# A change to a kernel

A Trainium2 kernel in Tile for eight cores. Each change is traced through the code before it is run; then its result is given, and at the end why.

## The inputs

From the reference program:

~~~python
kernel_name = 'mk_prb_d1_jaxref_r8_ec6bf3'
_drawn_inputs = setup_float32
def setup_float32(seed: int=0):
    np.random.seed(seed)
    _w = jnp.asarray
    def _L0_attn_setup():
        import jax, jax.numpy as jnp
        import numpy as np
        import math
        EMB = 128
        HEADS = 16
        B, S = (2, 256)
        key = jax.random.key(0)
        k_x, k_wq, k_bq, k_wu, k_bu = jax.random.split(key, 5)
        lim = 1.0 / math.sqrt(EMB)
        x = jax.random.normal(k_x, (B, S, EMB), dtype=jnp.float32)
        wq = jax.random.uniform(k_wq, (EMB, EMB), jnp.float32, -lim, lim)
        bq = jax.random.uniform(k_bq, (EMB,), jnp.float32, -lim, lim)
        wu = jax.random.uniform(k_wu, (EMB, EMB), jnp.float32, -lim, lim)
        bu = jax.random.uniform(k_bu, (EMB,), jnp.float32, -lim, lim)
        return {'x': x, 'wq': wq, 'bq': bq, 'wu': wu, 'bu': bu}
    _L0_attn_in = _L0_attn_setup()
    def _L0_ffn_setup():
        import jax, jax.numpy as jnp
        import numpy as np
        D_IN, D_HID = (128, 512)
        def _ternary(key, shape):
            return jax.random.randint(key, shape, -1, 2).astype(jnp.float32)
        def _tlin(x, w, s):
            return jnp.einsum('bsi,oi->bso', x, w) * s
        key = jax.random.key(0)
        ks = jax.random.split(key, 12)
        inv = lambda fan: 1.0 / np.sqrt(fan).astype(np.float32)
        return {'x': jax.random.normal(ks[0], (4, 256, D_IN), dtype=jnp.float32), 'w1_w': _ternary(ks[1], (D_HID, D_IN)), 'w1_s': jax.random.uniform(ks[2], (D_HID,), dtype=jnp.float32) * inv(D_IN), 'w2_w': _ternary(ks[3], (D_HID, D_IN)), 'w2_s': jax.random.uniform(ks[4], (D_HID,), dtype=jnp.float32) * inv(D_IN), 'h1_w': _ternary(ks[5], (D_HID, D_HID)), 'h1_s': jax.random.uniform(ks[6], (D_HID,), dtype=jnp.float32) * inv(D_HID), 'h2_w': _ternary(ks[7], (D_HID, D_HID)), 'h2_s': jax.random.uniform(ks[8], (D_HID,), dtype=jnp.float32) * inv(D_HID), 'w3_w': _ternary(ks[9], (D_IN, D_HID)), 'w3_s': jax.random.uniform(ks[10], (D_IN,), dtype=jnp.float32) * inv(D_HID)}
    _L0_ffn_in = _L0_ffn_setup()
    _d = {'L0_attn_x': _L0_attn_in['x'], 'L0_attn_wq': _L0_attn_in['wq'], 'L0_attn_bq': _L0_attn_in['bq'], 'L0_attn_wu': _L0_attn_in['wu'], 'L0_attn_bu': _L0_attn_in['bu'], 'L0_ffn_w1_w': _L0_ffn_in['w1_w'], 'L0_ffn_w1_s': _L0_ffn_in['w1_s'], 'L0_ffn_w2_w': _L0_ffn_in['w2_w'], 'L0_ffn_w2_s': _L0_ffn_in['w2_s'], 'L0_ffn_h1_w': _L0_ffn_in['h1_w'], 'L0_ffn_h1_s': _L0_ffn_in['h1_s'], 'L0_ffn_h2_w': _L0_ffn_in['h2_w'], 'L0_ffn_h2_s': _L0_ffn_in['h2_s'], 'L0_ffn_w3_w': _L0_ffn_in['w3_w'], 'L0_ffn_w3_s': _L0_ffn_in['w3_s']}
    _x0 = _d['L0_attn_x']
    _d['L0_attn_x'] = jax.random.normal(jax.random.fold_in(jax.random.key(0), 1), (32, 256, 128), dtype=_x0.dtype)
    del _x0
    return _d
def setup_float32(seed=0):
    import zlib
    import numpy as np
    out = dict(_drawn_inputs(seed))
    spreads = {}
    factors = {}
    for name, (base, spread) in spreads.items():
        noise = np.random.default_rng([zlib.crc32(name.encode()), seed]).standard_normal(out[name].shape)
        drawn = base * np.exp(spread * noise) if base else spread * noise
        out[name] = jnp.asarray(drawn.astype(out[name].dtype))
    for name, factor in factors.items():
        out[name] = (out[name] * factor).astype(out[name].dtype)
    return out
def setup_inputs():
    return {k: jnp.asarray(v).astype(jnp.bfloat16) for k, v in setup_float32(0).items()}
~~~

## The kernel

This version passes the check below.

~~~python
from contextlib import ExitStack
from concourse import mybir
from concourse.masks import make_identity
from concourse.replica_groups import get_cc_xor_peer_info
F32 = mybir.dt.float32
BF = mybir.dt.bfloat16
AF = mybir.ActivationFunctionType
OP = mybir.AluOpType
AX = mybir.AxisListType
ET = mybir.EngineType
def input_shard_spec():
    return {"L0_attn_x": (("core_a", "core_b", "hbm"), None, None)}
def kernel(tc, ins, outs):
    with ExitStack() as st:
        _body(tc, ins, outs, st)
def _body(tc, ins, outs, st):
    nc = tc.nc
    out = outs[0]
    x_d = ins["L0_attn_x"]
    sb = st.enter_context(tc.sbuf_pool(name="sb", bufs=1))
    pp = st.enter_context(tc.sbuf_pool(name="pp", bufs=3))
    early = st.enter_context(ExitStack())
    psS = early.enter_context(tc.psum_pool(name="psS", bufs=3))
    psM = early.enter_context(tc.psum_pool(name="psM", bufs=2))
    st.enter_context(tc.manual_schedule(engines={ET.PE, ET.Activation, ET.DVE, ET.SP, ET.Pool}))
    def sbt(name, shape, dt=BF):
        return sb.tile(shape, dt, name=name)
    def big():
        return psS.tile([128, 2, 512], F32, name="S")
    def bank():
        return psM.tile([128, 512], F32, name="M")
    cur = [None]
    evac = []
    def flush():
        for f in evac:
            f()
        evac.clear()
    def slot(first=False):
        if first or cur[0] is None:
            flush()
            cur[0] = bank()
            return cur[0][:, 0:256]
        return cur[0][:, 256:512]
    xs = sbt("xs", [128, 4, 2, 128])
    xv = x_d.rearrange("b (p a) e -> p b a e", a=2)
    nc.sync.dma_start(out=xs[:, 0:2], in_=xv[:, 0:2])
    nc.scalar.dma_start(out=xs[:, 2:4], in_=xv[:, 2:4])
    zz = sbt("zz", [128, 512])
    nc.vector.memset(zz[:], 0.0)
    bq4 = sbt("bq4", [128, 16])
    nc.vector.memset(bq4[:], 0.0)
    eps = sbt("eps", [128, 1], F32)
    nc.vector.memset(eps[:], 1e-5)
    scr = sbt("scr", [128, 2], F32)
    nc.scalar.activation(out=scr[:, 0:1], in_=eps[:], func=AF.Sqrt)
    wqz = sbt("wqz", [128, 16, 32])
    nc.vector.memset(wqz[:], 0.0)
    wqn = sbt("wqn", [128, 128])
    nc.scalar.dma_start(out=wqn[:], in_=ins["L0_attn_wq"][:, :])
    def tload(name, kc, n):
        t = sbt(name + "_t", [128, kc, n])
        for ci in range(kc):
            nc.sync.dma_start_transpose(out=t[:, ci, :], in_=ins[name][:, 128 * ci:128 * ci + 128])
        return t
    def bload(name, n):
        t = sbt(name + "_b", [128, n])
        nc.sync.dma_start(out=t[:], in_=ins[name].rearrange("(o e) -> o e", o=1).to_broadcast([128, n]))
        return t
    w1b = bload("L0_ffn_w1_s", 512)
    w1r = tload("L0_ffn_w1_w", 1, 512)
    w2b = bload("L0_ffn_w2_s", 512)
    w2r = tload("L0_ffn_w2_w", 1, 512)
    h1b = bload("L0_ffn_h1_s", 512)
    h1r = tload("L0_ffn_h1_w", 4, 512)
    bub = bload("L0_attn_bu", 128)
    wun = sbt("wun", [128, 128])
    nc.sync.dma_start(out=wun[:], in_=ins["L0_attn_wu"][:, :])
    h2b = bload("L0_ffn_h2_s", 512)
    h2r = tload("L0_ffn_h2_w", 4, 512)
    s3b = bload("L0_ffn_w3_s", 128)
    w3r = tload("L0_ffn_w3_w", 4, 128)
    ident = sbt("ident", [128, 128])
    make_identity(nc, ident[:])
    I32 = sbt("I32", [128, 4, 8])
    nc.gpsimd.tensor_copy(I32[:], ident[:].rearrange("p (x q) -> p x q", x=4)[:, :, 0:8])
    bqT = ins["L0_attn_bq"].rearrange("(j d) -> d j", d=8)
    for r in range(4):
        nc.gpsimd.dma_start(out=bq4[32 * r:32 * r + 8, :], in_=bqT)
    w1T = sbt("w1T", [128, 1, 512])
    w2T = sbt("w2T", [128, 1, 512])
    h1T = sbt("h1T", [128, 4, 512])
    h2T = sbt("h2T", [128, 4, 512])
    w3T = sbt("w3T", [128, 4, 128])
    def wscale(o, i, b, ci):
        nc.gpsimd.tensor_tensor(out=o[:, ci], in0=i[:, ci], in1=b[:], op=OP.mult)
    wt = big()
    def warm(n):
        for _ in range(n):
            nc.tensor.matmul(wt[:, 0, :], lhsT=zz[:, 0:128], rhs=zz[:], start=True, stop=True, skip_group_check=True)
    st6 = sbt("st6", [128, 8, 6], F32)
    mv = sbt("mv", [128, 8, 2], F32)
    sd = sbt("sd", [128, 8], F32)
    rstd = sbt("rstd", [128, 8], F32)
    xn = sbt("xn", [128, 8, 128])
    xT = sbt("xT", [128, 1024])
    def stats(i):
        nc.vector.bn_stats(out=st6[:, i, :], in_=xs[:, i // 2, i % 2, :])
    def aggr(hf):
        for i in range(4 * hf, 4 * hf + 4):
            nc.vector.bn_aggr(out=mv[:, i, :], in_=st6[:, i, :])
    def rs(hf):
        s4 = slice(4 * hf, 4 * hf + 4)
        nc.vector.reciprocal(out=rstd[:, s4], in_=sd[:, s4])
    def sq(hf):
        s4 = slice(4 * hf, 4 * hf + 4)
        nc.scalar.activation(out=sd[:, s4], in_=mv[:, s4, 1], func=AF.Sqrt, bias=eps[:, 0:1])
    def nrm_v(i):
        nc.vector.tensor_scalar(out=xn[:, i, :], in0=xs[:, i // 2, i % 2, :], scalar1=mv[:, i, 0:1],
                                scalar2=rstd[:, i:i + 1], op0=OP.subtract, op1=OP.mult)
    def nrm_p(i):
        nc.gpsimd.tensor_scalar(out=xn[:, i, :], in0=xs[:, i // 2, i % 2, :], scalar1=mv[:, i, 0:1],
                                scalar2=rstd[:, i:i + 1], op0=OP.subtract, op1=OP.mult)
    def tr_mm(tv, srcs):
        for q, sr in enumerate(srcs):
            nc.tensor.transpose(tv[:, q * 128:q * 128 + 128], sr, ident[:])
    def bf(ap):
        return ap.bitcast(BF)
    xb = bf(big()[:, 0, :])
    xc = bf(bank()[:])
    warm(8)
    tr_mm(xb[:, 0:128], [wqn[:]])
    for i in range(4):
        stats(i)
    aggr(0)
    sq(0)
    for i in range(4, 8):
        stats(i)
    rs(0)
    aggr(1)
    sq(1)
    nc.scalar.activation(out=scr[:, 1:2], in_=eps[:], func=AF.Silu)
    nc.scalar.copy(wqz[:, :, 0:8], xb[:, 0:128].rearrange("p (j d) -> p j d", d=8))
    wscale(w1T, w1r, w1b, 0)
    for i in range(4):
        nrm_v(i)
    rs(1)
    nrm_p(7)
    nrm_v(4)
    warm(3)
    tr_mm(xc[:, 0:512], [xn[:, i, :] for i in range(4)])
    nc.vector.tensor_copy(xT[:, 0:512], xc[:, 0:512])
    nrm_v(5)
    nrm_v(6)
    wscale(w2T, w2r, w2b, 0)
    for ci in range(4):
        wscale(h1T, h1r, h1b, ci)
    Vsb = sbt("Vsb", [128, 16, 2, 4, 9])
    nc.gpsimd.memset(Vsb[:, :, :, :, 8:9], 1.0)
    wur = sbt("wur", [128, 2, 4, 2, 2, 8])
    resid = sbt("resid", [128, 8, 128], F32)
    res2 = sbt("res2", [128, 8, 128], F32)
    ones = sbt("ones", [128, 1])
    nc.gpsimd.memset(ones[:], 1.0)
    def pool_late():
        wv = wun[:].rearrange("e (h b j d) -> e h j b d", h=2, b=4, j=2)
        for h in range(2):
            for jj in range(2):
                nc.gpsimd.tensor_copy(wur[:, jj, :, h], wv[:, h, jj].rearrange("e b (o d) -> e b o d", o=1).to_broadcast([128, 4, 2, 8]))
        nc.gpsimd.tensor_tensor(out=resid[:], in0=xs[:].rearrange("p b a e -> p (b a) e"),
                                in1=bub[:].rearrange("p (o e) -> p o e", o=1).to_broadcast([128, 8, 128]), op=OP.add)
    KX = sbt("KX", [128, 16, 16, 16])
    sil = sbt("sil", [128, 4, 1024])
    hT = sbt("hT", [128, 4, 1024])
    def q_mm(pv, y0, ny, j0, n, late=False):
        for jj in range(n):
            for r in range(4):
                nc.tensor.matmul(pv[32 * r:32 * r + 32, jj].rearrange("k y (a q) -> k y a q", a=2), lhsT=wqz[:, j0 + jj, :],
                                 rhs=xT[:, 256 * r:256 * r + 256].rearrange("k (a y q) -> k y a q", a=2, y=16)[:, y0:y0 + ny],
                                 start=True, stop=True, skip_group_check=True)
        def ev():
            nc.vector.tensor_tensor(out=KX[:, y0:y0 + ny, j0:j0 + n].rearrange("k y j q -> k j y q"), in0=pv,
                                    in1=bq4[:, j0:j0 + n].rearrange("k (j o q) -> k j o q", o=1, q=1).to_broadcast([128, n, ny, 16]), op=OP.add)
        if late:
            evac.append(ev)
        else:
            ev()
    def q_piece(y0):
        q_mm(big()[:].rearrange("k t (j y q) -> k (t j) y q", j=8, y=4), y0, 4, 0, 16)
    def q_late(jq, first=False):
        q_mm(slot(first).rearrange("k (j y q) -> k j y q", j=2, y=8), 8, 8, 2 * jq, 2, True)
    def a_piece(u, ps=None):
        hf, c = u // 4, u % 4
        ps = bank()[:] if ps is None else ps
        cs = slice(512 * hf, 512 * hf + 512)
        nc.tensor.matmul(ps, lhsT=w1T[:, 0, 128 * c:128 * c + 128], rhs=xT[:, cs], start=True, stop=True, skip_group_check=True)
        return lambda: nc.scalar.activation(out=sil[:, c, cs], in_=ps, func=AF.Silu)
    def b_chunk(k):
        cs = slice(256 * k, 256 * k + 256)
        t = big()
        for c in range(4):
            nc.tensor.matmul(t[:, c // 2, 256 * (c % 2):256 * (c % 2) + 256], lhsT=w2T[:, 0, 128 * c:128 * c + 128], rhs=xT[:, cs],
                             start=True, stop=True, skip_group_check=True)
        nc.vector.tensor_tensor(out=hT[:, :, cs], in0=t[:].rearrange("p t (c q) -> p (t c) q", c=2), in1=sil[:, :, cs], op=OP.mult)
    def b_piece(c, k, first=False):
        cs = slice(256 * k, 256 * k + 256)
        ps = slot(first)
        nc.tensor.matmul(ps, lhsT=w2T[:, 0, 128 * c:128 * c + 128], rhs=xT[:, cs], start=True, stop=True, skip_group_check=True)
        def ev():
            nc.vector.tensor_tensor(out=hT[:, c, cs], in0=ps, in1=sil[:, c, cs], op=OP.mult)
        evac.append(ev)
    def v_piece(y4, first=False):
        ps = slot(first)
        for y in range(4):
            for h in range(2):
                o = (2 * y + h) * 32
                nc.tensor.matmul(ps[:, o:o + 32], lhsT=KX[:, y4 + y, 8 * h:8 * h + 8].rearrange("k j q -> k (j q)"),
                                 rhs=I32[:].rearrange("p x i -> p (x i)"), start=True, stop=True, skip_group_check=True)
        def ev():
            nc.vector.tensor_copy(Vsb[:, y4:y4 + 4, :, :, 0:8].rearrange("p y h x i -> p (y h x) i"),
                                  ps.rearrange("p (k i) -> p k i", i=8))
        evac.append(ev)
    SC = 1.0 / (128.0 ** 0.5)
    On = sbt("On", [128, 16, 2, 4, 8])
    OT = sbt("OT", [128, 2, 4, 16, 8])
    rec = sbt("rec", [128, 16, 8], F32)
    okm = sbt("okm", [128, 16, 8])
    pre = sbt("pre", [128, 4, 1024])
    g1 = sbt("g1", [128, 4, 1024])
    g2 = sbt("g2", [128, 4, 1024])
    Ps = {}
    nxt = [None]
    def idle(n, w=512):
        if nxt[0] is None:
            nxt[0] = big()
        for _ in range(n):
            nc.tensor.matmul(nxt[0][:, 0, 0:w], lhsT=zz[:, 0:128], rhs=zz[:, 0:w], start=True, stop=True, skip_group_check=True)
    def fill(y):
        Ss = [nxt[0] if nxt[0] is not None else big(), big()]
        nxt[0] = None
        for h in range(2):
            for r in range(4):
                nc.tensor.matmul(Ss[r // 2][:, r % 2, 256 * h:256 * h + 256],
                                 lhsT=KX[32 * r:32 * r + 32, y, 8 * h:8 * h + 8].rearrange("k j q -> k (j q)"),
                                 rhs=KX[32 * r:32 * r + 32, y].rearrange("k j q -> k (j q)"), start=True, stop=True, skip_group_check=True)
        P = pp.tile([128, 4, 2, 256], BF, name="P")
        Ps[y] = (P, Ss)
    def expo(y, rp):
        P, Ss = Ps[y]
        nc.scalar.activation(out=P[:, 2 * rp:2 * rp + 2].rearrange("p r h q -> p (r h q)"), in_=Ss[rp][:].rearrange("p r q -> p (r q)"),
                             func=AF.Exp, scale=SC)
    Oe = sbt("Oe", [128, 16, 72], F32)
    def av_mm(po, P, y):
        pov = po.rearrange("p (k i) -> p k i", i=9)
        for r in range(4):
            for hq in range(2):
                for h in range(2):
                    nc.tensor.matmul(pov[:, 4 * (r // 2) + 2 * hq + r % 2, :], lhsT=P[:, r, h, 128 * hq:128 * hq + 128],
                                     rhs=Vsb[:, y, h, r, :], start=h == 0, stop=h == 1, skip_group_check=True)
    def av(y):
        P, _ = Ps[y]
        flush()
        cur[0] = bank()
        av_mm(cur[0][:, 0:72], P, y)
        def ev():
            nc.vector.tensor_copy(Oe[:, y, :], cur[0][:, 0:72])
        evac.append(ev)
    def norm_a(y0, n, eng):
        pk = Oe[:, y0:y0 + n].rearrange("p y (k i) -> p (y k) i", i=9)
        rk = rec[:, y0:y0 + n].rearrange("p y k -> p (y k)")
        nc.vector.reciprocal(out=rk, in_=pk[:, :, 8])
        nc.vector.tensor_scalar(out=okm[:, y0:y0 + n].rearrange("p y k -> p (y k)"), in0=pk[:, :, 8], scalar1=1e30, scalar2=None, op0=OP.is_le)
        eng.tensor_tensor(out=On[:, y0:y0 + n].rearrange("p y h x d -> p (y h x) d"), in0=pk[:, :, 0:8],
                          in1=rk.rearrange("p (k o) -> p k o", o=1).to_broadcast([128, 8 * n, 8]), op=OP.mult)
    def norm_b(y0, n):
        for xh in range(2):
            nc.vector.transpose(out=OT[:, xh, :, y0:y0 + n].rearrange("p k y q -> p y k q"),
                                in_=On[:, y0:y0 + n, xh].rearrange("p y x d -> p y (x d)"))
    def h1_piece(k, co, first=False):
        cs = slice(256 * k, 256 * k + 256)
        ps = slot(first)
        for ci in range(4):
            nc.tensor.matmul(ps, lhsT=h1T[:, ci, 128 * co:128 * co + 128], rhs=hT[:, ci, cs], start=ci == 0, stop=ci == 3, skip_group_check=True)
        def ev():
            nc.vector.tensor_copy(pre[:, co, cs], ps)
        evac.append(ev)
    WUZ = sbt("WUZ", [128, 2, 2, 128])
    mx = sbt("mx", [128, 2], F32)
    wuT = sbt("wuT", [128, 2, 128])
    def wu_tr(first=False):
        ps = slot(first)
        for k in range(2):
            nc.tensor.matmul(ps[:, k * 128:k * 128 + 128], lhsT=wur[:, k].rearrange("e b h x d -> e (b h x d)"), rhs=ident[:],
                             start=True, stop=True, skip_group_check=True)
        def ev():
            nc.vector.tensor_copy(wuT[:], ps.rearrange("p (k e) -> p k e", k=2))
            for xq in range(2):
                nc.gpsimd.tensor_scalar(out=WUZ[:, :, xq, :], in0=wuT[:], scalar1=mx[:, xq:xq + 1], scalar2=None, op0=OP.mult)
        evac.append(ev)
    def wu_mm(As):
        for a, A in enumerate(As):
            for xh in range(2):
                for k in range(2):
                    nc.tensor.matmul(A[:, 256 * xh:256 * xh + 256], lhsT=OT[:, xh, 2 * k + a].rearrange("p y q -> p (y q)"),
                                     rhs=WUZ[:, k].rearrange("p x e -> p (x e)"), start=k == 0, stop=k == 1, skip_group_check=True)
            nc.vector.tensor_tensor(out=res2[:, a::2], in0=A[:].rearrange("p (x e) -> p x e", x=4), in1=resid[:, a::2], op=OP.add)
    a_piece(0)()
    warm(1)
    tr_mm(xb[:, 512:1024], [xn[:, i, :] for i in range(4, 8)])
    nc.vector.tensor_copy(xT[:, 512:1024], xb[:, 512:1024])
    a_piece(1)()
    ab = big()
    acts = [a_piece(2, ab[:, 0, :]), a_piece(3, ab[:, 1, :])]
    for f in acts:
        f()
    q_piece(0)
    a_piece(4)()
    q_piece(4)
    a_piece(5)()
    b_chunk(0)
    a_piece(6)()
    b_chunk(1)
    a_piece(7)()
    idle(2)
    fill(0)
    nc.vector.tensor_reduce(out=mx[:], in_=ident[:].rearrange("p (b x d) -> p x b d", b=8, x=2), axis=AX.XY, op=OP.add)
    L = lambda f, *a: (lambda first: f(*a, first))
    H = [L(h1_piece, n // 4, n % 4) for n in range(16)]
    B = [L(b_piece, n % 4, n // 4) for n in range(16)]
    Q = [L(q_late, n) for n in range(8)]
    V = [L(v_piece, 4 * k) for k in range(4)]
    jobs = [[V[0], H[0], H[1]], [H[2], Q[0]], [Q[1], Q[2], V[1]], [H[3], Q[3]], [H[4], Q[4]], [H[5], Q[5]], [Q[6], Q[7], B[8]],
            [H[6], V[2], B[9]], [H[7], B[10], B[11]], [H[8], V[3]], [H[9], B[12], B[13]], [H[10], B[14], B[15]], [H[11], wu_tr],
            [H[12]], [], []]
    def run_jobs(js):
        for i, j in enumerate(js):
            j(i % 2 == 1)
    JD = [0, 1, 1, 1, 1, 1, 1, 2, 2, 1, 1, 1, 1, 1, 2, 2]
    for y in range(16):
        expo(y, 0)
        expo(y, 1)
        if y == 0:
            cur[0] = bank()
            run_jobs(jobs[y])
            flush()
        if y + 1 < 16:
            idle(JD[y])
            fill(y + 1)
        if y:
            av(y - 1)
            run_jobs(jobs[y])
            flush()
        if y and y % 4 == 0:
            norm_a(y - 4, 4, nc.gpsimd)
            pool_late() if y == 4 else None
        elif 4 < y < 11:
            i = (0, 1, 2, None, 3, 4)[y - 5]
            if i is not None and i < 4:
                wscale(h2T, h2r, h2b, i)
            elif i == 4:
                for ci in range(4):
                    wscale(w3T, w3r, s3b, ci)
        if y > 4 and y % 4 == 2:
            norm_b(y - 6, 4)
    H[13](True)
    H[14](False)
    av(15)
    H[15](False)
    flush()
    norm_a(12, 4, nc.vector)
    norm_b(12, 4)
    early.close()
    psH = st.enter_context(tc.psum_pool(name="psH", bufs=3, reuse_waits="tile"))
    psY = st.enter_context(tc.psum_pool(name="psY", bufs=5, reuse_waits="tile"))
    def ybank():
        return psY.tile([128, 512], F32, name="Y")
    def cols(t, u):
        if u < 6:
            return t[:, :, 128 * u:128 * u + 128]
        return t[:, :, 768:1024].rearrange("p c (a q) -> p c a q", a=2)[:, :, :, 64 * (u - 6):64 * (u - 6) + 64]
    def gelu1(c0, n):
        nc.scalar.activation(out=g1[:, :, c0:c0 + n], in_=pre[:, :, c0:c0 + n], func=AF.Gelu)
    for c0, n in ((0, 128), (128, 128), (256, 256), (512, 256), (768, 256)):
        gelu1(c0, n)
    Hs = {}
    Ys = {}
    def h2_mm(u):
        H = Hs[u] = psH.tile([128, 512], F32, name="H")
        rhs = cols(g1, u)
        for co in range(4):
            for ci in range(4):
                o = H[:, 128 * co:128 * co + 128]
                nc.tensor.matmul(o if u < 6 else o.rearrange("p (a q) -> p a q", a=2), lhsT=h2T[:, ci, 128 * co:128 * co + 128], rhs=rhs[:, ci],
                                 start=ci == 0, stop=ci == 3, skip_group_check=True)
        iv = H[:].rearrange("p (c q) -> p c q", c=4) if u < 6 else H[:].rearrange("p (c a q) -> p c a q", c=4, a=2)
        nc.scalar.activation(out=cols(g2, u), in_=iv, func=AF.Gelu)
    def fin(k):
        Y = ybank()
        if k < 3:
            Ys[k] = Y[:, 0:256].rearrange("p (a e) -> p a e", a=2)
            lts = [cols(g2, 2 * k + a) for a in range(2)]
        else:
            q = 64 * (k - 3)
            Ys[k] = Y[q:q + 64, 0:256].rearrange("p (a e) -> p a e", a=2)
            lts = [cols(g2, k + 3)[:, :, a] for a in range(2)]
        for a in range(2):
            for ci in range(4):
                nc.tensor.matmul(Ys[k][:, a], lhsT=lts[a][:, ci], rhs=w3T[:, ci, :], start=ci == 0, stop=ci == 3, skip_group_check=True)
    sok = sbt("sok", [1, 1], F32)
    bad = sbt("bad", [1, 1], mybir.dt.int32)
    h2_mm(0)
    h2_mm(1)
    h2_mm(2)
    okp = ybank()
    nc.tensor.matmul(okp[0:1, 0:128], lhsT=ones[:], rhs=okm[:].rearrange("p y k -> p (y k)"), start=True, stop=True, skip_group_check=True)
    nc.vector.tensor_reduce(out=sok[:], in_=okp[0:1, 0:128], axis=AX.X, op=OP.min)
    nc.vector.tensor_scalar(out=bad[:], in0=sok[:], scalar1=127.5, scalar2=None, op0=OP.is_lt)
    wu_mm((ybank(), ybank()))
    h2_mm(3)
    fin(0)
    h2_mm(4)
    h2_mm(5)
    fin(1)
    h2_mm(6)
    fin(2)
    h2_mm(7)
    fin(3)
    fin(4)
    mrow = sbt("mrow", [128, 4, 2], F32)
    PF = sbt("PF", [128, 4, 2, 256])
    PT = sbt("PT", [128, 4, 2, 256])
    def exact():
        Z = [Hs[5], Hs[6], Hs[7]]
        for y in range(16):
            for r in range(4):
                S = Z[r % 3][:].rearrange("p (h q) -> p h q", h=2)
                m = mrow[:, r]
                for h in range(2):
                    nc.tensor.matmul(S[:, h], lhsT=KX[32 * r:32 * r + 32, y, 8 * h:8 * h + 8].rearrange("k j q -> k (j q)"),
                                     rhs=KX[32 * r:32 * r + 32, y].rearrange("k j q -> k (j q)"), start=True, stop=True, skip_group_check=True)
                nc.vector.tensor_reduce(out=m, in_=S, axis=AX.X, op=OP.max)
                nc.vector.tensor_scalar(out=m, in0=m, scalar1=-SC, scalar2=None, op0=OP.mult)
                for h in range(2):
                    nc.scalar.activation(out=PF[:, r, h], in_=S[:, h], func=AF.Exp, scale=SC, bias=m[:, h:h + 1])
            for t in range(2):
                tv = bf(Z[t][:])
                for r in range(2):
                    for hk in range(2):
                        for hq in range(2):
                            o = 512 * r + 256 * hk + 128 * hq
                            nc.tensor.transpose(tv[:, o:o + 128], PF[:, 2 * t + r, hq, 128 * hk:128 * hk + 128], ident[:])
                nc.vector.tensor_copy(PT[:, 2 * t:2 * t + 2].rearrange("p r h q -> p (r h q)"), tv)
            av_mm(Z[2][:, 0:72], PT, y)
            nc.vector.tensor_copy(Oe[:, y, :], Z[2][:, 0:72])
        norm_a(0, 16, nc.vector)
        norm_b(0, 16)
        wu_mm(Z[0:2])
    evs = [sbt("ev%d" % k, [128, 8, 256]) for k in range(4)]
    for e in evs:
        nc.gpsimd.memset(e[:, 1:8], 0.0)
    parts = [(0, 0, 128), (1, 0, 128), (2, 0, 128), (3, 0, 64), (3, 64, 64)]
    evk = [evs[b][q:q + n] for b, q, n in parts]
    ov = out.rearrange("(R b) (p a) e -> p R b (a e)", R=8, a=2)
    with tc.collective(replica_groups=[list(range(8))], shared_outs=[e[:] for e in evs], sems=5) as cc:
        cc.wait_entry_barrier(synchronizes=[e[:] for e in evs])
        unsafe = nc.values_load(bad[0:1, 0:1], min_val=0, max_val=1)
        with tc.If(unsafe > 0):
            exact()
        for k, (b, q, n) in enumerate(parts):
            nc.vector.tensor_tensor(out=evk[k][:, 0, :].rearrange("p (a e) -> p a e", a=2), in0=Ys[k], in1=res2[q:q + n, 2 * b:2 * b + 2], op=OP.add)
        for arm in tc.SwitchCoreId([ET.Pool, ET.SP], n=128):
            r = arm.logical % 8
            for k, (b, q, n) in enumerate(parts):
                if r == 0:
                    peers = [get_cc_xor_peer_info(arm.logical ^ i, i) for i in range(1, 8)]
                    cc.wait_inc(cc.sems[k], sum(bin(p.peer_dma_mask).count("1") for p in peers), acquire=[evk[k]])
                    nc.sync.dma_start(out=ov[q:q + n, :, b, :], in_=evk[k])
                else:
                    p = get_cc_xor_peer_info(arm.logical, r)
                    cc.remote_dma(evk[k][:, r, :], evk[k][:, 0, :], remote_sem=cc.sems[k], pid=p.peer_pid,
                                  routing_id=p.peer_routing_id, dma_engine_mask=p.peer_dma_mask)
~~~

## The check

Each version is built for the chip and then run in the instruction-level simulator with its race detector on. The run must end, and the outputs must be finite and agree with the reference within bounds. A version can fail by a data race, a semaphore race, a deadlock, NaN or inf, wrong values, a read of memory that it has not written, or a refusal by the build. The simulator fills memory that was never written with NaN and refuses most reads of bytes that still belong to an earlier tile. Tile gives a tile its slot at its first write; tiles of one tag take their slots in the order in which the code first writes them, while other ready work may be reordered; a deadlock over slots is found when the kernel is built.

## Change 1, to the kernel above

~~~diff
--- before.py
+++ after.py
@@ -29,18 +29,23 @@
         return psS.tile([128, 2, 512], F32, name="S")
     def bank():
         return psM.tile([128, 512], F32, name="M")
-    cur = [None]
+    cur = [None, 2]
     evac = []
     def flush():
         for f in evac:
             f()
         evac.clear()
-    def slot(first=False):
-        if first or cur[0] is None:
+        cur[1] = 2
+    def slot():
+        if cur[1] == 2:
             flush()
-            cur[0] = bank()
+            cur[:] = bank(), 1
             return cur[0][:, 0:256]
+        cur[1] = 2
         return cur[0][:, 256:512]
+    def full():
+        flush()
+        return bank()
     xs = sbt("xs", [128, 4, 2, 128])
     xv = x_d.rearrange("b (p a) e -> p b a e", a=2)
     nc.sync.dma_start(out=xs[:, 0:2], in_=xv[:, 0:2])
@@ -125,21 +130,30 @@
             nc.tensor.transpose(tv[:, q * 128:q * 128 + 128], sr, ident[:])
     def bf(ap):
         return ap.bitcast(BF)
+    wqt = bf(wt[:, 1, :])[:, 0:128]
     xb = bf(big()[:, 0, :])
     xc = bf(bank()[:])
-    warm(8)
-    tr_mm(xb[:, 0:128], [wqn[:]])
+    Vsb = sbt("Vsb", [128, 16, 2, 4, 9])
+    wur = sbt("wur", [128, 2, 4, 2, 2, 8])
+    resid = sbt("resid", [128, 8, 128], F32)
+    res2 = sbt("res2", [128, 8, 128], F32)
+    ones = sbt("ones", [128, 1])
+    On = sbt("On", [128, 16, 4, 2, 2, 8])
+    nc.gpsimd.memset(Vsb[:, :, :, :, 8:9], 1.0)
+    nc.gpsimd.memset(ones[:], 1.0)
+    warm(7)
+    tr_mm(wqt, [wqn[:]])
     for i in range(4):
         stats(i)
     aggr(0)
     sq(0)
+    nc.scalar.copy(wqz[:, :, 0:8], wqt.rearrange("p (j d) -> p j d", d=8))
     for i in range(4, 8):
         stats(i)
     rs(0)
     aggr(1)
     sq(1)
-    nc.scalar.activation(out=scr[:, 1:2], in_=eps[:], func=AF.Silu)
-    nc.scalar.copy(wqz[:, :, 0:8], xb[:, 0:128].rearrange("p (j d) -> p j d", d=8))
+    nc.scalar.activation(out=scr[:, 1:2], in_=eps[:], func=AF.Exp)
     wscale(w1T, w1r, w1b, 0)
     for i in range(4):
         nrm_v(i)
@@ -154,62 +168,50 @@
     wscale(w2T, w2r, w2b, 0)
     for ci in range(4):
         wscale(h1T, h1r, h1b, ci)
-    Vsb = sbt("Vsb", [128, 16, 2, 4, 9])
-    nc.gpsimd.memset(Vsb[:, :, :, :, 8:9], 1.0)
-    wur = sbt("wur", [128, 2, 4, 2, 2, 8])
-    resid = sbt("resid", [128, 8, 128], F32)
-    res2 = sbt("res2", [128, 8, 128], F32)
-    ones = sbt("ones", [128, 1])
-    nc.gpsimd.memset(ones[:], 1.0)
+    nc.gpsimd.memset(On[:, :, :, 1], 0.0)
     def pool_late():
         wv = wun[:].rearrange("e (h b j d) -> e h j b d", h=2, b=4, j=2)
         for h in range(2):
             for jj in range(2):
-                nc.gpsimd.tensor_copy(wur[:, jj, :, h], wv[:, h, jj].rearrange("e b (o d) -> e b o d", o=1).to_broadcast([128, 4, 2, 8]))
+                nc.gpsimd.tensor_copy(wur[:, jj, :, :, h], wv[:, h, jj].rearrange("e b (o d) -> e b o d", o=1).to_broadcast([128, 4, 2, 8]))
         nc.gpsimd.tensor_tensor(out=resid[:], in0=xs[:].rearrange("p b a e -> p (b a) e"),
                                 in1=bub[:].rearrange("p (o e) -> p o e", o=1).to_broadcast([128, 8, 128]), op=OP.add)
     KX = sbt("KX", [128, 16, 16, 16])
     sil = sbt("sil", [128, 4, 1024])
     hT = sbt("hT", [128, 4, 1024])
-    def q_mm(pv, y0, ny, j0, n, late=False):
+    def q_mm(pv, y0, j0, n):
         for jj in range(n):
             for r in range(4):
                 nc.tensor.matmul(pv[32 * r:32 * r + 32, jj].rearrange("k y (a q) -> k y a q", a=2), lhsT=wqz[:, j0 + jj, :],
-                                 rhs=xT[:, 256 * r:256 * r + 256].rearrange("k (a y q) -> k y a q", a=2, y=16)[:, y0:y0 + ny],
+                                 rhs=xT[:, 64 * y0:64 * y0 + 256].rearrange("k (a y r q) -> k r y a q", a=2, y=4, r=4)[:, r],
                                  start=True, stop=True, skip_group_check=True)
-        def ev():
-            nc.vector.tensor_tensor(out=KX[:, y0:y0 + ny, j0:j0 + n].rearrange("k y j q -> k j y q"), in0=pv,
-                                    in1=bq4[:, j0:j0 + n].rearrange("k (j o q) -> k j o q", o=1, q=1).to_broadcast([128, n, ny, 16]), op=OP.add)
-        if late:
-            evac.append(ev)
-        else:
-            ev()
-    def q_piece(y0):
-        q_mm(big()[:].rearrange("k t (j y q) -> k (t j) y q", j=8, y=4), y0, 4, 0, 16)
-    def q_late(jq, first=False):
-        q_mm(slot(first).rearrange("k (j y q) -> k j y q", j=2, y=8), 8, 8, 2 * jq, 2, True)
-    def a_piece(u, ps=None):
-        hf, c = u // 4, u % 4
-        ps = bank()[:] if ps is None else ps
-        cs = slice(512 * hf, 512 * hf + 512)
-        nc.tensor.matmul(ps, lhsT=w1T[:, 0, 128 * c:128 * c + 128], rhs=xT[:, cs], start=True, stop=True, skip_group_check=True)
-        return lambda: nc.scalar.activation(out=sil[:, c, cs], in_=ps, func=AF.Silu)
-    def b_chunk(k):
+    def q_ev(pv, y0, ya, ny, j0, n):
+        nc.vector.tensor_tensor(out=KX[:, y0 + ya:y0 + ya + ny, j0:j0 + n].rearrange("k y j q -> k j y q"), in0=pv[:, :, ya:ya + ny],
+                                in1=bq4[:, j0:j0 + n].rearrange("k (j o q) -> k j o q", o=1, q=1).to_broadcast([128, n, ny, 16]), op=OP.add)
+    def q_pair(k, jh):
+        pv = full()[:].rearrange("k (j y q) -> k j y q", j=8, y=4)
+        q_mm(pv, 4 * k, 8 * jh, 8)
+        evac.append(lambda: q_ev(pv, 4 * k, 0, 4, 8 * jh, 8))
+    th = [sbt("th%d" % i, [128, 512], F32) for i in range(4)]
+    def a_mm(u, ps):
+        nc.tensor.matmul(ps, lhsT=w1T[:, 0, 128 * (u % 4):128 * (u % 4) + 128], rhs=xT[:, 512 * (u // 4):512 * (u // 4) + 512],
+                         start=True, stop=True, skip_group_check=True)
+    def a_act(u, ps):
+        nc.scalar.activation(out=th[u % 4][:], in_=ps, func=AF.Tanh, scale=0.5)
+    def a_ev(u, ps):
+        nc.vector.scalar_tensor_tensor(out=sil[:, u % 4, 512 * (u // 4):512 * (u // 4) + 512], in0=th[u % 4][:], scalar=1.0, in1=ps,
+                                       op0=OP.add, op1=OP.mult)
+    def b_pair(k, h):
         cs = slice(256 * k, 256 * k + 256)
-        t = big()
-        for c in range(4):
-            nc.tensor.matmul(t[:, c // 2, 256 * (c % 2):256 * (c % 2) + 256], lhsT=w2T[:, 0, 128 * c:128 * c + 128], rhs=xT[:, cs],
+        ps = full()
+        for i in range(2):
+            c = 2 * h + i
+            nc.tensor.matmul(ps[:, 256 * i:256 * i + 256], lhsT=w2T[:, 0, 128 * c:128 * c + 128], rhs=xT[:, cs],
                              start=True, stop=True, skip_group_check=True)
-        nc.vector.tensor_tensor(out=hT[:, :, cs], in0=t[:].rearrange("p t (c q) -> p (t c) q", c=2), in1=sil[:, :, cs], op=OP.mult)
-    def b_piece(c, k, first=False):
-        cs = slice(256 * k, 256 * k + 256)
-        ps = slot(first)
-        nc.tensor.matmul(ps, lhsT=w2T[:, 0, 128 * c:128 * c + 128], rhs=xT[:, cs], start=True, stop=True, skip_group_check=True)
-        def ev():
-            nc.vector.tensor_tensor(out=hT[:, c, cs], in0=ps, in1=sil[:, c, cs], op=OP.mult)
-        evac.append(ev)
-    def v_piece(y4, first=False):
-        ps = slot(first)
+        evac.append(lambda: nc.vector.tensor_tensor(out=hT[:, 2 * h:2 * h + 2, cs], in0=ps[:].rearrange("p (c q) -> p c q", c=2),
+                                                    in1=sil[:, 2 * h:2 * h + 2, cs], op=OP.mult))
+    def v_piece(y4):
+        ps = slot()
         for y in range(4):
             for h in range(2):
                 o = (2 * y + h) * 32
@@ -220,8 +222,7 @@
                                   ps.rearrange("p (k i) -> p k i", i=8))
         evac.append(ev)
     SC = 1.0 / (128.0 ** 0.5)
-    On = sbt("On", [128, 16, 2, 4, 8])
-    OT = sbt("OT", [128, 2, 4, 16, 8])
+    OT = sbt("OT", [128, 4, 16, 4, 8])
     rec = sbt("rec", [128, 16, 8], F32)
     okm = sbt("okm", [128, 16, 8])
     pre = sbt("pre", [128, 4, 1024])
@@ -254,101 +255,118 @@
         for r in range(4):
             for hq in range(2):
                 for h in range(2):
-                    nc.tensor.matmul(pov[:, 4 * (r // 2) + 2 * hq + r % 2, :], lhsT=P[:, r, h, 128 * hq:128 * hq + 128],
+                    nc.tensor.matmul(pov[:, 2 * r + hq, :], lhsT=P[:, r, h, 128 * hq:128 * hq + 128],
                                      rhs=Vsb[:, y, h, r, :], start=h == 0, stop=h == 1, skip_group_check=True)
     def av(y):
         P, _ = Ps[y]
-        flush()
-        cur[0] = bank()
-        av_mm(cur[0][:, 0:72], P, y)
-        def ev():
-            nc.vector.tensor_copy(Oe[:, y, :], cur[0][:, 0:72])
-        evac.append(ev)
+        ps = slot()
+        av_mm(ps[:, 0:72], P, y)
+        evac.append(lambda: nc.vector.tensor_copy(Oe[:, y, :], ps[:, 0:72]))
     def norm_a(y0, n, eng):
-        pk = Oe[:, y0:y0 + n].rearrange("p y (k i) -> p (y k) i", i=9)
-        rk = rec[:, y0:y0 + n].rearrange("p y k -> p (y k)")
-        nc.vector.reciprocal(out=rk, in_=pk[:, :, 8])
-        nc.vector.tensor_scalar(out=okm[:, y0:y0 + n].rearrange("p y k -> p (y k)"), in0=pk[:, :, 8], scalar1=1e30, scalar2=None, op0=OP.is_le)
-        eng.tensor_tensor(out=On[:, y0:y0 + n].rearrange("p y h x d -> p (y h x) d"), in0=pk[:, :, 0:8],
-                          in1=rk.rearrange("p (k o) -> p k o", o=1).to_broadcast([128, 8 * n, 8]), op=OP.mult)
+        pk = Oe[:, y0:y0 + n].rearrange("p y (s h i) -> p (y s) h i", s=4, h=2)
+        rk = rec[:, y0:y0 + n].rearrange("p y (s h) -> p (y s) h", s=4)
+        nc.vector.reciprocal(out=rk, in_=pk[:, :, :, 8])
+        nc.vector.tensor_scalar(out=okm[:, y0:y0 + n].rearrange("p y (s h) -> p (y s) h", s=4), in0=pk[:, :, :, 8],
+                                scalar1=1e30, scalar2=None, op0=OP.is_le)
+        eng.tensor_tensor(out=On[:, y0:y0 + n, :, 0].rearrange("p y s h d -> p (y s) h d"), in0=pk[:, :, :, 0:8],
+                          in1=rk.rearrange("p s (h o) -> p s h o", o=1).to_broadcast([128, 4 * n, 2, 8]), op=OP.mult)
     def norm_b(y0, n):
-        for xh in range(2):
-            nc.vector.transpose(out=OT[:, xh, :, y0:y0 + n].rearrange("p k y q -> p y k q"),
-                                in_=On[:, y0:y0 + n, xh].rearrange("p y x d -> p y (x d)"))
-    def h1_piece(k, co, first=False):
+        nc.vector.transpose(out=OT[:, :, y0:y0 + n].rearrange("p k y r q -> p (y r) k q"),
+                            in_=On[:, y0:y0 + n].rearrange("p y r z h d -> p (y r) (z h d)"))
+    def h1_mm(ps, k, co):
         cs = slice(256 * k, 256 * k + 256)
-        ps = slot(first)
         for ci in range(4):
             nc.tensor.matmul(ps, lhsT=h1T[:, ci, 128 * co:128 * co + 128], rhs=hT[:, ci, cs], start=ci == 0, stop=ci == 3, skip_group_check=True)
-        def ev():
-            nc.vector.tensor_copy(pre[:, co, cs], ps)
-        evac.append(ev)
-    WUZ = sbt("WUZ", [128, 2, 2, 128])
-    mx = sbt("mx", [128, 2], F32)
+    def h1_piece(k, co):
+        ps = slot()
+        h1_mm(ps, k, co)
+        evac.append(lambda: nc.vector.tensor_copy(pre[:, co, 256 * k:256 * k + 256], ps))
+    def h1_pair(k, h):
+        ps = full()
+        for i in range(2):
+            h1_mm(ps[:, 256 * i:256 * i + 256], k, 2 * h + i)
+        evac.append(lambda: nc.vector.tensor_copy(pre[:, 2 * h:2 * h + 2, 256 * k:256 * k + 256], ps[:].rearrange("p (c q) -> p c q", c=2)))
     wuT = sbt("wuT", [128, 2, 128])
-    def wu_tr(first=False):
-        ps = slot(first)
+    def wu_tr():
+        ps = slot()
         for k in range(2):
-            nc.tensor.matmul(ps[:, k * 128:k * 128 + 128], lhsT=wur[:, k].rearrange("e b h x d -> e (b h x d)"), rhs=ident[:],
+            nc.tensor.matmul(ps[:, k * 128:k * 128 + 128], lhsT=wur[:, k].rearrange("e b z h d -> e (b z h d)"), rhs=ident[:],
                              start=True, stop=True, skip_group_check=True)
-        def ev():
-            nc.vector.tensor_copy(wuT[:], ps.rearrange("p (k e) -> p k e", k=2))
-            for xq in range(2):
-                nc.gpsimd.tensor_scalar(out=WUZ[:, :, xq, :], in0=wuT[:], scalar1=mx[:, xq:xq + 1], scalar2=None, op0=OP.mult)
-        evac.append(ev)
-    def wu_mm(As):
-        for a, A in enumerate(As):
-            for xh in range(2):
-                for k in range(2):
-                    nc.tensor.matmul(A[:, 256 * xh:256 * xh + 256], lhsT=OT[:, xh, 2 * k + a].rearrange("p y q -> p (y q)"),
-                                     rhs=WUZ[:, k].rearrange("p x e -> p (x e)"), start=k == 0, stop=k == 1, skip_group_check=True)
-            nc.vector.tensor_tensor(out=res2[:, a::2], in0=A[:].rearrange("p (x e) -> p x e", x=4), in1=resid[:, a::2], op=OP.add)
-    a_piece(0)()
-    warm(1)
+        evac.append(lambda: nc.vector.tensor_copy(wuT[:], ps.rearrange("p (k e) -> p k e", k=2)))
+    def wu_mm(k, ps):
+        for a in range(2):
+            for jj in range(2):
+                nc.tensor.matmul(ps[:, 128 * a:128 * a + 128], lhsT=OT[:, 2 * jj + a, 4 * k:4 * k + 4].rearrange("p y r q -> p (y r q)"),
+                                 rhs=wuT[:, jj, :], start=jj == 0, stop=jj == 1, skip_group_check=True)
+        return lambda: nc.vector.tensor_tensor(out=res2[:, 2 * k:2 * k + 2], in0=ps.rearrange("p (a e) -> p a e", a=2),
+                                               in1=resid[:, 2 * k:2 * k + 2], op=OP.add)
+    def wu_piece(k):
+        evac.append(wu_mm(k, slot()))
+    aps = [bank()[:]]
+    a_mm(0, aps[0])
+    a_act(0, aps[0])
+    tq = big()
+    q0 = tq[:].rearrange("k t (j y q) -> k (t j) y q", j=8, y=4)
+    q_mm(q0, 0, 0, 16)
     tr_mm(xb[:, 512:1024], [xn[:, i, :] for i in range(4, 8)])
+    q_ev(q0, 0, 0, 2, 0, 16)
+    aps.append(bank()[:])
+    ab = big()
+    aps += [ab[:, 0, :], ab[:, 1, :]]
+    for u in (1, 2, 3):
+        a_mm(u, aps[u])
+        a_act(u, aps[u])
     nc.vector.tensor_copy(xT[:, 512:1024], xb[:, 512:1024])
-    a_piece(1)()
-    ab = big()
-    acts = [a_piece(2, ab[:, 0, :]), a_piece(3, ab[:, 1, :])]
-    for f in acts:
-        f()
-    q_piece(0)
-    a_piece(4)()
-    q_piece(4)
-    a_piece(5)()
-    b_chunk(0)
-    a_piece(6)()
-    b_chunk(1)
-    a_piece(7)()
-    idle(2)
+    q_ev(q0, 0, 2, 2, 0, 16)
+    for u in (2, 3, 0, 1):
+        a_ev(u, aps[u])
     fill(0)
-    nc.vector.tensor_reduce(out=mx[:], in_=ident[:].rearrange("p (b x d) -> p x b d", b=8, x=2), axis=AX.XY, op=OP.add)
-    L = lambda f, *a: (lambda first: f(*a, first))
+    L = lambda f, *a: (lambda: f(*a))
     H = [L(h1_piece, n // 4, n % 4) for n in range(16)]
-    B = [L(b_piece, n % 4, n // 4) for n in range(16)]
-    Q = [L(q_late, n) for n in range(8)]
+    HH = [L(h1_pair, n // 2, n % 2) for n in range(8)]
+    BB = [L(b_pair, n // 2, n % 2) for n in range(8)]
+    QQ = [L(q_pair, n // 2, n % 2) for n in range(8)]
     V = [L(v_piece, 4 * k) for k in range(4)]
-    jobs = [[V[0], H[0], H[1]], [H[2], Q[0]], [Q[1], Q[2], V[1]], [H[3], Q[3]], [H[4], Q[4]], [H[5], Q[5]], [Q[6], Q[7], B[8]],
-            [H[6], V[2], B[9]], [H[7], B[10], B[11]], [H[8], V[3]], [H[9], B[12], B[13]], [H[10], B[14], B[15]], [H[11], wu_tr],
-            [H[12]], [], []]
-    def run_jobs(js):
-        for i, j in enumerate(js):
-            j(i % 2 == 1)
-    JD = [0, 1, 1, 1, 1, 1, 1, 2, 2, 1, 1, 1, 1, 1, 2, 2]
+    W = [L(wu_piece, k) for k in range(4)]
+    jobs = [[V[0], BB[0], BB[1]],
+            [QQ[2], BB[2]],
+            [QQ[3], BB[3]],
+            [H[0], HH[1]],
+            [H[1], V[1]],
+            [H[4], QQ[4]],
+            [H[5], QQ[5]],
+            [H[6], BB[4]],
+            [V[2], H[7], BB[5]],
+            [H[8], QQ[6]],
+            [H[9], QQ[7]],
+            [H[10], BB[6], wu_tr],
+            [V[3], H[11], BB[7]],
+            [H[12], W[0]],
+            [H[13], W[1]],
+            [W[2]]]
+    A = {2: 4, 3: 5, 4: 6, 5: 7}
+    JD = [1, 1, 0, 0, 0, 0, 0, 0, 0, 0, 0, 0, 0, 0, 1, 2]
     for y in range(16):
         expo(y, 0)
         expo(y, 1)
         if y == 0:
-            cur[0] = bank()
-            run_jobs(jobs[y])
+            for j in jobs[0]:
+                j()
             flush()
         if y + 1 < 16:
             idle(JD[y])
             fill(y + 1)
+        if y in A:
+            pa = full()[:]
+            a_mm(A[y], pa)
+            a_act(A[y], pa)
         if y:
             av(y - 1)
-            run_jobs(jobs[y])
+            for j in jobs[y]:
+                j()
             flush()
+        if y in A:
+            a_ev(A[y], pa)
         if y and y % 4 == 0:
             norm_a(y - 4, 4, nc.gpsimd)
             pool_late() if y == 4 else None
@@ -361,10 +379,9 @@
                     wscale(w3T, w3r, s3b, ci)
         if y > 4 and y % 4 == 2:
             norm_b(y - 6, 4)
-    H[13](True)
-    H[14](False)
     av(15)
-    H[15](False)
+    H[14]()
+    H[15]()
     flush()
     norm_a(12, 4, nc.vector)
     norm_b(12, 4)
@@ -378,7 +395,7 @@
             return t[:, :, 128 * u:128 * u + 128]
         return t[:, :, 768:1024].rearrange("p c (a q) -> p c a q", a=2)[:, :, :, 64 * (u - 6):64 * (u - 6) + 64]
     def gelu1(c0, n):
-        nc.scalar.activation(out=g1[:, :, c0:c0 + n], in_=pre[:, :, c0:c0 + n], func=AF.Gelu)
+        nc.scalar.activation(out=g1[:, :, c0:c0 + n], in_=pre[:, :, c0:c0 + n], func=AF.Gelu, scale=0.5)
     for c0, n in ((0, 128), (128, 128), (256, 256), (512, 256), (768, 256)):
         gelu1(c0, n)
     Hs = {}
@@ -414,7 +431,7 @@
     nc.tensor.matmul(okp[0:1, 0:128], lhsT=ones[:], rhs=okm[:].rearrange("p y k -> p (y k)"), start=True, stop=True, skip_group_check=True)
     nc.vector.tensor_reduce(out=sok[:], in_=okp[0:1, 0:128], axis=AX.X, op=OP.min)
     nc.vector.tensor_scalar(out=bad[:], in0=sok[:], scalar1=127.5, scalar2=None, op0=OP.is_lt)
-    wu_mm((ybank(), ybank()))
+    wu_mm(3, ybank()[:, 0:256])()
     h2_mm(3)
     fin(0)
     h2_mm(4)
@@ -453,7 +470,8 @@
             nc.vector.tensor_copy(Oe[:, y, :], Z[2][:, 0:72])
         norm_a(0, 16, nc.vector)
         norm_b(0, 16)
-        wu_mm(Z[0:2])
+        for k in range(4):
+            wu_mm(k, Z[k % 2][:, 0:256])()
     evs = [sbt("ev%d" % k, [128, 8, 256]) for k in range(4)]
     for e in evs:
         nc.gpsimd.memset(e[:, 1:8], 0.0)
~~~

### Trace

1. The diff, hunk by hunk:
- `slot`/`full`: new half-bank bookkeeping on tag `M` (psM, 2 slots).
- The wq transpose moves to `wt` bank 1. The Pool memsets move up. `On` grows to [128,16,4,2,2,8].
- `wur` index order changes. `q_mm` gets a new column map. `a_piece` becomes Tanh plus `scalar_tensor_tensor` through `th`. `b_pair` and `q_pair` are new.
- `OT` becomes [128,4,16,4,8].
- `av_mm`, `norm_a`, `norm_b` and `wu_mm` are re-indexed, and `WUZ` and `mx` are removed. The prologue and job table are new.
- The tail is reordered, Gelu gets `scale=0.5`, and `wu_mm` is called per k.

2. Does `q_mm` still group the same tokens? An `xT` column is 256·b + 128·a + p.
- The old map used r = batch and p = 8y+q, so one group is 8 values of p.
- The new map reads columns `64*y0:64*y0+256` with y0 = 4k, which is batch k, and p = 32y+8r+q. Group 4y+r lands at `KX[32r.., 4k+y]`, so the same 64 groups are only relabelled.
- Each j takes 4·16 = 64 columns, so 8 j fill one 512-column bank. `q0` puts j 8..15 in bank 1.
- The two prologue `q_ev` calls cover `KX` y 0:2 and 2:4.

3. Does the output projection invert that map?
- An `av_mm` output partition is (j' 8, a 2, q 8), and its slot `2*r+hq` matches `(s h i)` in `norm_a`: strides 72 and 18 merge as (y s).
- `On[:, y, r, 0, h, d]` receives data. z = 1 is zeroed by `nc.gpsimd.memset(On[:, :, :, 1], 0.0)` before the first `norm_b`.
- The DVE transpose works on 32×32 blocks, as the Trainium skill page "VectorE: DVE Perf Modes" states. Block b has partitions (jj, a, q) and free (z h d), so the result is `OT[(b z h d), 2jj+a, y, r, q]`.
- The feature index is 8(8h+2b+jj)+d, which equals `(h b j d)` in `wv`. `wur[:, jj, :, :, h]` is [128,4,2,8], fully written over h and jj, and `wuT` rows are `(b z h d)`. The z = 1 rows meet zeros.
- `lhsT` columns `(y r q)` equal 32y+8r+q = p, and the result goes to `res2[:, 2k+a]`. The map closes.

4. Is the silu rewrite consistent? (tanh(x/2)+1)·x = 2·silu(x), so `sil`, `hT` and `pre` double. The only reader of `pre` is `gelu1`, and `scale=0.5` undoes the factor. `a_ev` has one SBUF tensor input and one PSUM tensor input; the Trainium skill page "PSUM — Partial Sum Buffer" allows VectorE at most one from PSUM. `a_act` and `a_ev` read one bank from two engines, and the write-then-read of `th` orders them.

5. Who writes each operand before its first read in the job table?
- `fill(4)` at y=3 needs QQ[2], QQ[3], flushed at y=1, 2. `fill(8)` at y=7 needs QQ[4], QQ[5] (y=5, 6). `fill(12)` at y=11 needs QQ[6], QQ[7] (y=9, 10).
- V[0..3] run at y=0, 4, 8, 12. `av(0)`, `av(4)`, `av(8)`, `av(12)` run at y=1, 5, 9, 13.
- BB[0..3] read `sil` columns 0:512, written by the prologue `a_ev`. BB[4..7] (y=7, 8, 11, 12) read 512:1024, written by `a_ev(4..7)` at y=2..5.
- H[0], HH[1] (co 2, 3) and H[1] follow BB[0], BB[1]. H[4..7] follow BB[3]. H[8] at y=9 follows BB[5] at y=8. H[12] at y=13 follows BB[7] at y=12. With H[14] and H[15] in the tail, all 16 pieces of `pre` are written.
- `wu_tr` at y=11 follows `pool_late` at y=4.
- W[0] (y=13), W[1] (y=14) and W[2] (y=15) need `norm_b(0)`, `norm_b(4)` and `norm_b(8)`, issued at y=6, 10 and the end of y=14. `wu_mm(3, ...)` follows `norm_b(12, 4)`.
Every read has an earlier writer.

6. Do the psS slots (3) suffice in the prologue? First writes come as `wt`, `tq`, `xb`, `ab`.
- `ab` needs one of the three gone, and `wt` is the first. Its last users are `warm(3)` and the `wqz` copy, both issued earlier, and `warm(1)` is removed.
- `fill(0)` needs two slots. `tq` is freed by the second `q_ev` and `xb` by the `xT` copy. These DVE instructions depend only on PE work issued before `fill(0)`.
- `idle(1)` at y=0 takes the slot of `ab`, freed by `a_ev(2)` and `a_ev(3)`.
- Only `xb[:, 512:1024]` is read, and `tr_mm` writes that half.

7. Do the psM slots (2) suffice?
- Prologue: `xc`, then `aps[0]`, then `aps[1]`, which takes the slot of `xc` after the `xT[:, 0:512]` copy. V[0] and BB[0] take the slots that `a_ev(0)` and `a_ev(1)` free.
- y=2 is the tight case, since `pa` stays live until `a_ev` at the end of the trip. `pa` holds one slot and `av(1)` takes the other. `full()` in QQ[3] flushes the `Oe` copy first, so QQ[3] takes that second slot. BB[3] flushes `q_ev` and takes it again.
- y=3: `pa`; `av` and H[0] share a bank; HH[1] comes after a flush. y=4 and y=5 have the same shape.
- Live tiles never exceed two, because each `bank()` call follows a `flush()`. A slot is given at first write from those released, so QQ[3] need not wait for `pa`.
- A strict rotation would make QQ[3] wait for `a_ev`, which sits behind `q_ev` on DVE. No printed line imposes a rotation.

8. Can `slot()` hand out a half of an evacuated bank? At y=1, `av` sets `cur[1]=1`, and `full()` calls `flush()`, which resets it to 2. At y=11 `wu_tr` therefore opens a new bank. Each lambda captures its own `ps`. Groups that share a bank (`av` then H, or a=0 then a=1 in `wu_mm`) each finish before the next `start=True`, so cleared bits cost no partial sum.

9. Remaining places.
- psY now sees 7 tiles. `okp` and the `wu_mm` tile are released before Y3 and Y4 need slots.
- In `exact`, `Z[k % 2]` is read by the call's own add before it is reused.
- `mx` and `WUZ` have no readers left.
- SBUF grows by 8 KiB for `th` and 4 KiB for `On` and `OT`, to roughly 152 KiB of about 208 KiB.
- The new GpSimd operands are all in SBUF.

10. Forecast. The layouts invert correctly, the factor 2 is undone, and every read has an earlier writer. The riskiest new access is the QQ[3] matmul at y=2, which needs an `M` slot while `pa` is held. The `flush()` inside `full()` closes it by issuing the release of the `av` bank first. A slot deadlock at build is the residual risk. The version is expected to pass.

Verdict before the run: it passes the check (chance of passing: 64 in 100).

### Result

The version passed the check.

## Why change 1 passed

A near version read memory that it had not written, or went out of bounds:

~~~text
concourse.bass_interp.WorkerFailure: Worker process crashed during simulation: 1 (exit code 1), 2 (exit code 1), 3 (exit code 1), 4 (exit code 1), 5 (exit code 1), 6 (exit code 1), 7 (exit code 1), 8 (exit code 1)
Worker 1 raised RuntimeError: Attempt to read data for sbuf tensor wuT_256 (id: 58) accessed memory that's uninitialized
(The other workers' errors are in this exception's `raised`, and on stderr.)
~~~

From that version to this one:

~~~diff
--- before.py
+++ after.py
@@ -340,7 +340,7 @@
             [H[8], QQ[6]],
             [H[9], QQ[7]],
-            [H[10], BB[6]],
+            [H[10], BB[6], wu_tr],
             [V[3], H[11], BB[7]],
-            [H[12], wu_tr, W[0]],
+            [H[12], W[0]],
             [H[13], W[1]],
             [W[2]]]
~~~

The weakest place is `wuT`. `wu_tr` only issues matmuls. The write of `wuT` is a queued lambda, `evac.append(lambda: nc.vector.tensor_copy(wuT[:], ...))`, issued at the next `flush()`. The rule comes from the code: `slot()` flushes only when `cur[1] == 2`, and its second-half branch returns without flushing.

The near version ran `[H[12], wu_tr, W[0]]` at y=13:
- `av(12)` and H[12] filled one bank.
- `wu_tr` opened a new bank and left `cur[1]` at 1.
- `wu_piece(0)` took columns 256:512 with no flush, so `wu_mm` issued matmuls with `rhs=wuT[:, jj, :]` while the copy still sat in `evac`.

Tile derives dependencies from the traced order, so those matmuls had no earlier writer to wait for. This fits the message, a read of `wuT_256` that is uninitialized. The message names only the tensor; W[0] is the only reader of `wuT` that the near version issues before the copy.

This version has `[H[10], BB[6], wu_tr]` at y=11. The `flush()` after `for j in jobs[y]` issues the copy in that trip, two trips before W[0] at y=13. The later readers, W[1], W[2], `wu_mm(3, ...)` and `exact`, come after it too. Neither version was run on a chip.

The trace in hindsight. Step 5 decided the forecast but skipped the nearest risk. It tied `wu_tr` to `pool_late` and W[0] to `norm_b(0)`, and never named the `flush()` at y=11 that writes `wuT` before W[0]. "Every read has an earlier writer" is true but was untested for `wuT`. Step 8 asked whether a half bank was already evacuated, not whether a reader could precede a queued copy.

Step 7 is false in "each `bank()` call follows a `flush()`": three prologue calls (`xc`, `aps[0]`, `aps[1]`) have none. It holds inside the loop.

Step 7 also rested on a guess that slots do not rotate strictly. The successful build settles that QQ[3] at y=2 does not deadlock.

To carry over. When a job table is reordered and evacuations are deferred through `evac`, date each write at the `flush()` that issues it, not at the job that queues it. Check that a flush lies between the producer job and the first reader, since the second-half branch of `slot()` does not flush.
